# A change to a kernel

A Trainium2 kernel in Tile for eight cores. Each change is traced through the code before it is run; then its result is given, and at the end why.

## The inputs

From the reference program:

~~~python
kernel_name = 'mk_seq_postln_d1_jaxref_r8_093476'
_drawn_inputs = setup_float32
def setup_float32(seed: int=0):
    np.random.seed(seed)
    _w = jnp.asarray
    def _L0_attn_setup():
        import jax, jax.numpy as jnp
        import numpy as np
        HIDDEN = 256
        HEADS = 16
        HEAD_DIM = HIDDEN // HEADS
        NEG = -10000000000.0
        key = jax.random.key(0)
        k1, k2, k3 = jax.random.split(key, 3)
        x = jax.random.normal(k1, (2, 256, HIDDEN), dtype=jnp.float32)
        w_qkv = jax.random.normal(k2, (HIDDEN, 3 * HIDDEN), dtype=jnp.float32) / np.sqrt(HIDDEN)
        w_out = jax.random.normal(k3, (HIDDEN, HIDDEN), dtype=jnp.float32) / np.sqrt(HIDDEN)
        return {'x': x, 'w_qkv': w_qkv, 'w_out': w_out}
    _L0_attn_in = _L0_attn_setup()
    def _L0_ffn_setup():
        import jax, jax.numpy as jnp
        import numpy as np
        NUM_EXPERTS = 32
        TOP_K = 4
        HIDDEN = 256
        INTER = 96
        key = jax.random.key(0)
        k1, k2, k3, k4 = jax.random.split(key, 4)
        hidden_states = jax.random.normal(k1, (4, 64, HIDDEN), dtype=jnp.float32)
        gate = jax.random.normal(k2, (HIDDEN, NUM_EXPERTS), dtype=jnp.float32) * 0.02
        gate_up_proj = jax.random.normal(k3, (NUM_EXPERTS, HIDDEN, 2 * INTER), dtype=jnp.float32) * 0.02
        down_proj = jax.random.normal(k4, (NUM_EXPERTS, INTER, HIDDEN), dtype=jnp.float32) * 0.02
        return {'hidden_states': hidden_states, 'gate': gate, 'gate_up_proj': gate_up_proj, 'down_proj': down_proj}
    _L0_ffn_in = _L0_ffn_setup()
    _d = {'L0_attn_x': _L0_attn_in['x'], 'L0_attn_w_qkv': _L0_attn_in['w_qkv'], 'L0_attn_w_out': _L0_attn_in['w_out'], 'L0_ffn_gate': _L0_ffn_in['gate'], 'L0_ffn_gate_up_proj': _L0_ffn_in['gate_up_proj'], 'L0_ffn_down_proj': _L0_ffn_in['down_proj']}
    _x0 = _d['L0_attn_x']
    _d['L0_attn_x'] = jax.random.normal(jax.random.fold_in(jax.random.key(0), 1), (4, 512, 256), dtype=_x0.dtype)
    del _x0
    return _d
def setup_float32(seed=0):
    import zlib
    import numpy as np
    out = dict(_drawn_inputs(seed))
    spreads = {}
    factors = {'L0_ffn_gate': 8.0, 'L0_ffn_gate_up_proj': 8.0, 'L0_ffn_down_proj': 8.0}
    for name, (base, spread) in spreads.items():
        noise = np.random.default_rng([zlib.crc32(name.encode()), seed]).standard_normal(out[name].shape)
        drawn = base * np.exp(spread * noise) if base else spread * noise
        out[name] = jnp.asarray(drawn.astype(out[name].dtype))
    for name, factor in factors.items():
        out[name] = (out[name] * factor).astype(out[name].dtype)
    return out
def setup_inputs():
    return {k: jnp.asarray(v).astype(jnp.bfloat16) for k, v in setup_float32(0).items()}
~~~

## The kernel

This version passes the check below. Lines that stand in the diff are not repeated here, as marked.

~~~python
import contextlib
import ml_dtypes
import numpy as np
from concourse import bass, mybir
from concourse.masks import make_identity
from concourse.libnrt import (
    PhysicalAddress,
    get_dma_mask_from_physical,
    logical_to_physical_core_id,
)
FP32 = mybir.dt.float32
BF16 = mybir.dt.bfloat16
I32 = mybir.dt.int32
AF = mybir.ActivationFunctionType
ALU = mybir.AluOpType
AX = mybir.AxisListType
NORM_LIMIT = 39000.0
def input_shard_spec():
    return {"L0_attn_x": (("core_a", "core_b"), None, None)}
NEG = -1e30
def mask_table():
    t = np.zeros((2, 128, 384), np.float32)
    k = np.arange(128)
    r = np.arange(64)
    for p in range(2):
        m = np.where(k[:, None] <= 2 * r[None, :] + p, 0.0, NEG)
        t[p, :, 0:64] = m
        t[p, :, 64:128] = m
        for b2 in range(2):
            for kk in range(2):
                if kk < b2:
                    ok = np.ones((64, 128), bool)
                elif kk == b2:
                    ok = k[None, :] <= 2 * r[:, None] + p
                else:
                    ok = np.zeros((64, 128), bool)
                t[p, 64 * b2:64 * b2 + 64, 128 + 128 * kk:256 + 128 * kk] = np.where(ok, 0.0, NEG)
    return t.astype(ml_dtypes.bfloat16)
def gather_route(arm):
    rank = arm.logical % 8
    base = arm.logical - rank
    def phys(r):
        return logical_to_physical_core_id(base + r, arm.node_id_4, trn_type="TRN2")
    lead = phys(0)
    masks = [get_dma_mask_from_physical(phys(r), lead) for r in range(8)]
    return rank, PhysicalAddress.from_phys(lead, node_id=arm.node_id_4), masks
def kernel(tc, ins, outs):
    nc = tc.nc
    x_d = ins["L0_attn_x"]
    wqkv_d = ins["L0_attn_w_qkv"]
    wout_d = ins["L0_attn_w_out"]
    gate_d = ins["L0_ffn_gate"]
    gup_d = ins["L0_ffn_gate_up_proj"]
    dwn_d = ins["L0_ffn_down_proj"]
    out = outs[0]
    mask_d = nc.inline_tensor(mask_table())
    with contextlib.ExitStack() as st:
        cp = st.enter_context(tc.sbuf_pool(name="const", bufs=1))
        wk = st.enter_context(tc.sbuf_pool(name="work", bufs=2))
        hp = st.enter_context(tc.sbuf_pool(name="hwork", bufs=8))
        big = st.enter_context(tc.psum_pool(name="big", bufs=3))
        accp = st.enter_context(tc.psum_pool(name="accp", bufs=1))
        miscp = st.enter_context(tc.psum_pool(name="miscp", bufs=1))
        wqkvr = wqkv_d.rearrange("(p c) n -> p c n", c=2)
        xr = x_d[0].rearrange("(t p) h -> p t h", p=128)
# ... lines 66 to 79 stand in the diff
        x_loc = cp.tile([128, 2, 256], BF16, name="x_loc")
        xq = x_d[0].rearrange("(t i q) h -> q i t h", q=2, i=128)
        wgu = []
        dwn = cp.tile([128, 8, 3, 256], BF16, name="dwn")
        def load_experts(q):
            w = cp.tile([128, 2, 2, 8, 96], BF16, name=f"wgu{q}")
            for c in range(2):
                for gu in range(2):
                    nc.sync.dma_start(out=w[:, c, gu],
                                      in_=gup_d[8 * q:8 * q + 8, c::2, 96 * gu:96 * gu + 96].rearrange("e p f -> p e f"))
            wgu.append(w)
            nc.sync.dma_start(
                out=dwn[:, 2 * q:2 * q + 2],
                in_=dwn_d[8 * q:8 * q + 8].rearrange("(g a) (b j) d -> (a b) g j d", a=4, j=3),
            )
        nc.sync.dma_start(out=wout[:], in_=wout_d.rearrange("(p c) n -> p c n", c=2))
        nc.sync.dma_start(out=x_loc[:], in_=xq[bass.ds(par, 1)])
        nc.sync.dma_start(out=gate[:], in_=gate_d.rearrange("(p c) n -> p c n", c=2))
        for q in range(4):
            load_experts(q)
        warm = cp.tile([128, 512], BF16, name="warm")
        nc.vector.memset(warm[:], 0.0)
        ident = cp.tile([128, 128], BF16, name="ident")
        make_identity(nc, ident[:])
        wqk = cp.tile([128, 2, 2, 16, 32], BF16, name="wqk")
        nc.gpsimd.memset(wqk[:, :, 1, :, 16:32], 0.0)
        nc.vector.memset(wqk[:, :, 0, :, 16:32], 0.0)
        kones = cp.tile([128, 1], FP32, name="kones")
        nc.vector.reduce_sum(out=kones[:], in_=ident[:].rearrange("p (j d) -> p j d", d=32)[:, :, 16:17], axis=AX.XY)
        kfix = cp.tile([128, 1], FP32, name="kfix")
        nc.vector.tensor_scalar(out=kfix[:], in0=kones[:], scalar1=1e38, scalar2=-1e38, op0=ALU.mult, op1=ALU.add)
        nc.vector.tensor_tensor(out=kfix[:], in0=kfix[:], in1=kones[:], op=ALU.add)
        blk = cp.tile([128, 4], BF16, name="blk")
        with nc.allow_low_precision("sums of one entry"):
            nc.vector.reduce_sum(out=blk[:], in_=ident[:].rearrange("p (j d) -> p j d", d=32), axis=AX.X)
        mhalf = cp.tile([128, 1], FP32, name="mhalf")
        nc.vector.memset(mhalf[:], -0.5)
        P_A = cp.tile([128, 16, 256], BF16, name="P_A")
        P_B = cp.tile([128, 16, 512], BF16, name="P_B")
        V = cp.tile([128, 4, 16, 17], BF16, name="V")
        nc.gpsimd.memset(V[:, :, :, 16:17], 1.0)
        nc.gpsimd.memset(P_A[:, :, 0:64], 0.0)
        nc.gpsimd.memset(P_B[:, :, 0:64], 0.0)
        e4 = cp.tile([128, 32], BF16, name="e4")
        with nc.allow_low_precision("sums of one entry"):
            nc.vector.reduce_sum(out=e4[:], in_=ident[:].rearrange("p (k e) -> p e k", k=4), axis=AX.X)
        E128 = cp.tile([128, 32, 32], BF16, name="E128")
        nc.gpsimd.tensor_copy(out=E128[:], in_=e4[:, :, None].to_broadcast([128, 32, 32]))
        iota = cp.tile([128, 4, 32], mybir.dt.uint32, name="iota")
# ... lines 129 to 249 stand in the diff
                mx = fp.tile([128, 16], FP32, name="mx")
                m2 = fp.tile([128, 2], FP32, name="m2")
                sm = fp.tile([128, 2, 256], FP32, name="sm")
                for g in range(4):
                    for jp in range(2):
                        ps = big.tile([128, 2, 512], FP32, name="big")
                        for jj in range(2):
                            j = 2 * jp + jj
                            rows = slice(32 * j, 32 * j + 32)
                            nc.tensor.matmul(ps[:, jj, 0:128 * nk], lhsT=qT[rows, g, 128 * t:128 * t + 128],
                                             rhs=kT[rows, g, 0:128 * nk], start=True, stop=True, tile_position=(32 * j, 0))
                        h0 = 4 * g + 2 * jp
                        nc.vector.tensor_tensor(out=sm[:], in0=ps[:, :, 128 * nk - 256:128 * nk],
                                                in1=cmask[:, None, :].to_broadcast([128, 2, 256]), op=ALU.add)
                        nc.vector.reduce_max(out=mx[:, h0:h0 + 2], in_=sm[:], axis=AX.X)
                        if t:
                            nc.vector.reduce_max(out=m2[:], in_=ps[:, :, 0:256], axis=AX.X)
                            nc.vector.tensor_tensor(out=mx[:, h0:h0 + 2], in0=mx[:, h0:h0 + 2], in1=m2[:], op=ALU.max)
                nc.vector.tensor_scalar(out=kT[:], in0=kT[:], scalar1=kfix[:], scalar2=None, op0=ALU.max)
                nm = fp.tile([128, 16, 32], BF16, name="nm")
                nc.vector.memset(nm[:], 0.0)
                nc.vector.tensor_scalar(out=nm[:, :, 16:17], in0=mx[:, :, None], scalar1=-1.0, scalar2=None, op0=ALU.mult)
                pn = miscp.tile([128, 4, 128], BF16, name="misc")
                for g in range(4):
# ... lines 274 to 306 stand in the diff
            ve = wk.tile([128, 1], FP32, name="ve")
# ... lines 308 to 337 stand in the diff
            nc.vector.max_index(out=ix[:], in_max=mx[:], in_values=pl[:])
            ex = wk.tile([128, 4], FP32, name="ex")
            sm = wk.tile([128, 1], FP32, name="sm")
            if t:
                dm = wk.tile([128, 4], FP32, name="dm")
                nc.vector.tensor_scalar(out=dm[:], in0=mx[:, 0:4], scalar1=mx[:, 0:1], scalar2=None, op0=ALU.subtract)
                nc.gpsimd.tensor_tensor(out=ex[:], in0=econ[:], in1=dm[:], op=ALU.pow)
                nc.vector.reduce_sum(out=sm[:], in_=ex[:], axis=AX.X)
            else:
                nm = wk.tile([128, 1], FP32, name="nm1")
                nc.vector.tensor_scalar(out=nm[:], in0=mx[:, 0:1], scalar1=-1.0, scalar2=None, op0=ALU.mult)
                nc.scalar.activation(out=ex[:], in_=mx[:, 0:4], func=AF.Exp, bias=nm[:], accum_out=sm[:])
            oh = wk.tile([128, 4, 32], BF16, name="oh")
            nc.vector.tensor_tensor(out=oh[:], in0=iota[:], in1=ix[:, 0:4, None].to_broadcast([128, 4, 32]), op=ALU.is_equal)
            rsm = wk.tile([128, 1], FP32, name="rsm")
            nc.vector.reciprocal(out=rsm[:], in_=sm[:])
# ... lines 354 to 392 stand in the diff
        def gather(t):
            for arm in tc.SwitchCoreId([mybir.EngineType.Pool, mybir.EngineType.SP], n=256):
                rank, lead, masks = gather_route(arm)
                tcc.remote_dma(every[:, t, rank, :], mine[:, t, :], remote_sem=tcc.sems[t],
                               pid=lead.pnc, routing_id=lead.rid, dma_engine_mask=masks[rank])
                if rank == 0:
# ... lines 399 to 430 stand in the diff
~~~

## The check

Each version is built for the chip and then run in the instruction-level simulator with its race detector on. The run must end, and the outputs must be finite and agree with the reference within bounds. A version can fail by a data race, a semaphore race, a deadlock, NaN or inf, wrong values, a read of memory that it has not written, or a refusal by the build. The simulator fills memory that was never written with NaN and refuses most reads of bytes that still belong to an earlier tile. Tile gives a tile its slot at its first write; tiles of one tag take their slots in the order in which the code first writes them, while other ready work may be reordered; a deadlock over slots is found when the kernel is built.

## Change 1, to the kernel above

~~~diff
--- before.py
+++ after.py
@@ -66,14 +66,14 @@
         wqk_raw = cp.tile([128, 2, 2, 256], BF16, name="wqk_raw")
         x_sb = cp.tile([128, 4, 256], BF16, name="x_sb")
         wv = cp.tile([128, 2, 256], BF16, name="wv")
-        nc.sync.dma_start(out=wqk_raw[:, :, 1], in_=wqkvr[:, :, 256:512])
-        nc.scalar.dma_start(out=x_sb[:, 0:2], in_=xr[:, 0:2])
+        nc.sync.dma_start(out=x_sb[:, 0:2], in_=xr[:, 0:2])
+        nc.scalar.dma_start(out=wqk_raw[:, :, 1], in_=wqkvr[:, :, 256:512])
         nc.sync.dma_start(out=wqk_raw[:, :, 0], in_=wqkvr[:, :, 0:256])
         nc.scalar.dma_start(out=x_sb[:, 2:4], in_=xr[:, 2:4])
+        nc.sync.dma_start(out=wv[:], in_=wqkvr[:, :, 512:768])
         par = nc.sync.partition_id() % 2
         mask_all = cp.tile([128, 384], BF16, name="mask")
         nc.sync.dma_start(out=mask_all[:], in_=mask_d[bass.ds(par, 1), :, :])
-        nc.sync.dma_start(out=wv[:], in_=wqkvr[:, :, 512:768])
         cmask = mask_all[:, 128:384]
         gate = cp.tile([128, 2, 32], BF16, name="gate")
         wout = cp.tile([128, 2, 256], BF16, name="wout")
@@ -129,121 +129,118 @@
         nc.gpsimd.iota(iota[:], pattern=[[0, 4], [1, 32]], base=0, channel_multiplier=0)
         econ = cp.tile([128, 4], FP32, name="econ")
         nc.gpsimd.memset(econ[:], float(np.e))
-        pw = miscp.tile([128, 512], FP32, name="misc")
-        for i in range(6):
-            nc.tensor.matmul(pw[:], lhsT=warm[:, 0:128], rhs=warm[:], start=True, stop=True)
-        nc.vector.tensor_copy(out=wqk[:, :, 1, :, 0:16], in_=wqk_raw[:, :, 1].rearrange("p c (h d) -> p c h d", d=16))
-        nc.scalar.copy(out=wqk[:, :, 0, :, 0:16], in_=wqk_raw[:, :, 0].rearrange("p c (h d) -> p c h d", d=16))
         ppar = nc.tensor.partition_id() % 2
         xT = cp.tile([128, 2, 512], BF16, name="xT")
         kT = cp.tile([128, 4, 512], BF16, name="kT")
         qT = cp.tile([128, 4, 256], BF16, name="qT")
-        def project(hf):
-            pt = big.tile([128, 2, 1024], BF16, name="big")
+        mine = cp.tile([128, 2, 256], BF16, name="mine")
+        def keep_warm(ap, n=1):
+            for _ in range(n):
+                nc.tensor.matmul(ap, lhsT=warm[:, 0:128], rhs=warm[:, 0:ap.free_size()], start=True, stop=True)
+        def xh(hf):
+            return xT[:, :, 256 * hf:256 * hf + 256]
+        def transpose_x(hf, n):
+            pt = miscp.tile([128, 1024], BF16, name="misc")
+            if n:
+                keep_warm(pt[:].bitcast(FP32), n)
             for c in range(2):
                 for t in range(2):
-                    nc.tensor.transpose(pt[:, 0, 256 * c + 128 * t:256 * c + 128 * t + 128], x_sb[:, 2 * hf + t, c::2], ident[:])
-            xh = xT[:, :, 256 * hf:256 * hf + 256]
-            nc.vector.tensor_copy(out=xh, in_=pt[:, 0, 0:512].rearrange("p (c n) -> p c n", c=2))
+                    nc.tensor.transpose(pt[:, 256 * c + 128 * t:256 * c + 128 * t + 128], x_sb[:, 2 * hf + t, c::2], ident[:])
+            nc.vector.tensor_copy(out=xh(hf), in_=pt[:, 0:512].rearrange("p (c n) -> p c n", c=2))
+        def project(hf, gp, n, q_eng):
             pk = big.tile([128, 2, 512], FP32, name="big")
-            pk4 = pk[:].rearrange("p b (g n) -> p (b g) n", g=2)
-            for g in range(4):
+            if n:
+                keep_warm(pk[:, 0, :], n)
+            g0 = 2 * gp
+            for s in range(2):
                 for c in range(2):
-                    nc.tensor.matmul(pk4[:, g, :], lhsT=wqk[:, c, 1, 4 * g:4 * g + 4, :], rhs=xh[:, c, :],
-                                     start=(c == 0), stop=(c == 1))
-            kh = kT[:, :, 256 * hf:256 * hf + 256]
-            if hf == 0:
-                nc.vector.tensor_copy(out=kh[:, 0:2], in_=pk4[:, 0:2])
-                nc.scalar.copy(out=kh[:, 2:4], in_=pk4[:, 2:4])
+                    nc.tensor.matmul(pk[:, 0, 256 * s:256 * s + 256], lhsT=wqk[:, c, 1, 4 * (g0 + s):4 * (g0 + s) + 4, :],
+                                     rhs=xh(hf)[:, c, :], start=(c == 0), stop=(c == 1))
+            nc.vector.tensor_copy(out=kT[:, g0:g0 + 2, 256 * hf:256 * hf + 256],
+                                  in_=pk[:, 0, :].rearrange("p (g n) -> p g n", g=2))
+            for s in range(2):
+                for c in range(2):
+                    rhs = xh(hf)[:, c, :].rearrange("p (i q) -> p q i", q=2)[:, bass.ds(ppar, 1), :]
+                    nc.tensor.matmul(pk[:, 1, 128 * s:128 * s + 128], lhsT=wqk[:, c, 0, 4 * (g0 + s):4 * (g0 + s) + 4, :],
+                                     rhs=rhs, start=(c == 0), stop=(c == 1))
+            q_out = qT[:, g0:g0 + 2, 128 * hf:128 * hf + 128]
+            q_in = pk[:, 1, 0:256].rearrange("p (g n) -> p g n", g=2)
+            if q_eng == "act":
+                nc.scalar.copy(out=q_out, in_=q_in)
             else:
-                nc.vector.tensor_copy(out=kh, in_=pk4)
-            pq = big.tile([128, 2, 512], FP32, name="big")
-            pq4 = pq[:, 0, :].rearrange("p (g n) -> p g n", g=4)
-            for g in range(4):
-                for c in range(2):
-                    rhs = xh[:, c, :].rearrange("p (i q) -> p q i", q=2)[:, bass.ds(ppar, 1), :]
-                    nc.tensor.matmul(pq4[:, g, :], lhsT=wqk[:, c, 0, 4 * g:4 * g + 4, :], rhs=rhs,
-                                     start=(c == 0), stop=(c == 1))
-            qh = qT[:, :, 128 * hf:128 * hf + 128]
-            if hf == 0:
-                nc.scalar.copy(out=qh, in_=pq4)
-            else:
-                nc.vector.tensor_copy(out=qh, in_=pq4)
+                nc.vector.tensor_copy(out=q_out, in_=q_in)
+        def project_v(hf):
+            pvt = accp.tile([128, 512], FP32, name="acc")
             for t in range(2):
                 for c in range(2):
-                    nc.tensor.matmul(pq[:, 1, 256 * t:256 * t + 256], lhsT=xh[:, c, 128 * t:128 * t + 128], rhs=wv[:, c, :],
+                    nc.tensor.matmul(pvt[:, 256 * t:256 * t + 256], lhsT=xh(hf)[:, c, 128 * t:128 * t + 128], rhs=wv[:, c, :],
                                      start=(c == 0), stop=(c == 1))
-            nc.vector.tensor_copy(out=V[:, 2 * hf:2 * hf + 2, :, 0:16],
-                                  in_=pq[:, 1, :].rearrange("p (t h d) -> p t h d", t=2, d=16))
-        flags = cp.tile([1, 2], I32, name="flags")
-        mnorm = cp.tile([128, 2, 2], BF16, name="mnorm")
-        pm_sb = cp.tile([1, 2, 2], FP32, name="pm_sb")
-        def norms(hf):
-            ks = wk.tile([128, 4, 256], BF16, name="ks")
-            qs = wk.tile([128, 4, 128], BF16, name="qs")
+            nc.vector.tensor_copy(out=V[:, 2 * hf:2 * hf + 2, :, 0:16], in_=pvt[:].rearrange("p (t h d) -> p t h d", t=2, d=16))
+        flags = cp.tile([1, 1], I32, name="flags")
+        ks = cp.tile([128, 2, 4, 256], BF16, name="ks")
+        qs = cp.tile([128, 2, 4, 128], BF16, name="qs")
+        def squares(hf):
             kh = kT[:, :, 256 * hf:256 * hf + 256]
             qh = qT[:, :, 128 * hf:128 * hf + 128]
-            nc.gpsimd.tensor_tensor(out=ks[:], in0=kh, in1=kh, op=ALU.mult)
-            nc.gpsimd.tensor_tensor(out=qs[:], in0=qh, in1=qh, op=ALU.mult)
-            pn = miscp.tile([128, 12, 4], FP32, name="misc")
-            for g in range(4):
-                for t in range(2):
-                    nc.tensor.matmul(pn[:, 2 * g + t, :], lhsT=ks[:, g, 128 * t:128 * t + 128], rhs=blk[:], start=True, stop=True)
-                nc.tensor.matmul(pn[:, 8 + g, :], lhsT=qs[:, g, :], rhs=blk[:], start=True, stop=True)
+            nc.gpsimd.tensor_tensor(out=ks[:, hf], in0=kh, in1=kh, op=ALU.mult)
+            nc.gpsimd.tensor_tensor(out=qs[:, hf], in0=qh, in1=qh, op=ALU.mult)
+        def norms_1():
+            pn = miscp.tile([128, 24, 4], FP32, name="misc")
+            for hf in range(2):
+                for g in range(4):
+                    for t in range(2):
+                        nc.tensor.matmul(pn[:, 8 * hf + 2 * g + t, :], lhsT=ks[:, hf, g, 128 * t:128 * t + 128], rhs=blk[:], start=True, stop=True)
+                    nc.tensor.matmul(pn[:, 16 + 4 * hf + g, :], lhsT=qs[:, hf, g, :], rhs=blk[:], start=True, stop=True)
+            mnorm = wk.tile([128, 2], BF16, name="mnorm")
             with nc.allow_low_precision("a bound with a margin"):
-                nc.vector.reduce_max(out=mnorm[:, hf, 0:1], in_=pn[:, 0:8, :], axis=AX.XY)
-                nc.vector.reduce_max(out=mnorm[:, hf, 1:2], in_=pn[:, 8:12, :], axis=AX.XY)
-            if hf:
-                nc.vector.tensor_tensor(out=mnorm[:, 1, 0:1], in0=mnorm[:, 1, 0:1], in1=mnorm[:, 0, 0:1], op=ALU.max)
+                nc.vector.reduce_max(out=mnorm[:, 0:1], in_=pn[:, 0:16, :], axis=AX.XY)
+                nc.vector.reduce_max(out=mnorm[:, 1:2], in_=pn[:, 16:24, :], axis=AX.XY)
+            return mnorm
+        def norms_2(mnorm):
             pt = miscp.tile([1, 2, 128], FP32, name="misc")
             for i in range(2):
-                nc.tensor.matmul(pt[0:1, i, :], lhsT=mnorm[:, hf, i:i + 1], rhs=ident[:], start=True, stop=True)
-            nc.vector.reduce_max(out=pm_sb[:, hf, :], in_=pt[:], axis=AX.X)
-            nc.vector.tensor_scalar(out=flags[:, hf:hf + 1], in0=pm_sb[:, hf, 0:1], scalar1=pm_sb[:, hf, 1:2],
+                nc.tensor.matmul(pt[0:1, i, :], lhsT=mnorm[:, i:i + 1], rhs=ident[:], start=True, stop=True)
+            pm = wk.tile([1, 2], FP32, name="pm")
+            nc.vector.reduce_max(out=pm[:], in_=pt[:], axis=AX.X)
+            nc.vector.tensor_scalar(out=flags[:], in0=pm[:, 0:1], scalar1=pm[:, 1:2],
                                     scalar2=NORM_LIMIT, op0=ALU.mult, op1=ALU.is_gt)
-        mine = cp.tile([128, 2, 256], BF16, name="mine")
-        def scores_A():
-            for gp in range(2):
-                for jp in range(2):
-                    ps = big.tile([128, 2, 512], FP32, name="big")
+        def scores_A(gp, jp):
+            ps = big.tile([128, 2, 512], FP32, name="big")
+            for jj in range(2):
+                nc.tensor.matmul(ps[:, jj, 0:384].rearrange("p (s k) -> p s k", s=2)[:, :, 0:128], lhsT=ident[:],
+                                 rhs=mask_all[:, None, 0:128].to_broadcast([128, 2, 128]),
+                                 start=True, stop=False, skip_group_check=True)
+            for s in range(2):
+                g = 2 * gp + s
+                lo = 192 * s
+                for w0, k0, q0, n in ((64, 0, 0, 128), (0, 128, 64, 64)):
                     for jj in range(2):
-                        nc.tensor.matmul(ps[:, jj, 0:384].rearrange("p (s k) -> p s k", s=2)[:, :, 0:128], lhsT=ident[:],
-                                         rhs=mask_all[:, None, 0:128].to_broadcast([128, 2, 128]),
-                                         start=True, stop=False, skip_group_check=True)
-                    for s in range(2):
-                        g = 2 * gp + s
-                        for jj in range(2):
-                            j = 2 * jp + jj
-                            lo = 192 * s
-                            rows = slice(32 * j, 32 * j + 32)
-                            nc.tensor.matmul(ps[:, jj, lo + 64:lo + 192], lhsT=kT[rows, g, 0:128], rhs=qT[rows, g, 0:128],
-                                             start=False, stop=True, tile_position=(32 * j, 0),
-                                             skip_group_check=True)
-                            nc.tensor.matmul(ps[:, jj, lo:lo + 64], lhsT=kT[rows, g, 128:256], rhs=qT[rows, g, 64:128],
-                                             start=False, stop=True, tile_position=(32 * j, 0),
-                                             skip_group_check=True)
-                    dst = P_A[:].rearrange("p (gp s jp jj) k -> p gp jp jj s k", gp=2, s=2, jp=2)[:, gp, jp, :, :, 64:256]
-                    nc.scalar.activation(out=dst, in_=ps[:, :, 0:384].rearrange("p b (s k) -> p b s k", s=2),
-                                         func=AF.Exp, scale=0.25)
-        def scores_B():
-            for g in range(4):
-                for jp in range(2):
-                    ps = big.tile([128, 2, 512], FP32, name="big")
-                    for jj in range(2):
-                        nc.tensor.matmul(ps[:, jj, :].rearrange("p (n k) -> p n k", k=64)[:, 0:6:5, :], lhsT=ident[:],
-                                         rhs=mask_all[:, 0:128].rearrange("p (n k) -> p n k", k=64),
-                                         start=True, stop=False, skip_group_check=True)
-                    for kt in range(4):
-                        for jj in range(2):
-                            j = 2 * jp + jj
-                            rows = slice(32 * j, 32 * j + 32)
-                            n = 64 if kt == 3 else 128
-                            o0 = 0 if kt == 3 else 64 + 128 * kt
-                            nc.tensor.matmul(ps[:, jj, o0:o0 + n], lhsT=kT[rows, g, 128 * kt:128 * kt + 128],
-                                             rhs=qT[rows, g, 256 - n:256], start=False, stop=True,
-                                             tile_position=(32 * j, 0), skip_group_check=True)
-                    h0 = 4 * g + 2 * jp
-                    nc.scalar.activation(out=P_B[:, h0:h0 + 2, 64:512], in_=ps[:, :, 0:448], func=AF.Exp, scale=0.25)
+                        j = 2 * jp + jj
+                        rows = slice(32 * j, 32 * j + 32)
+                        nc.tensor.matmul(ps[:, jj, lo + w0:lo + w0 + n], lhsT=kT[rows, g, k0:k0 + 128], rhs=qT[rows, g, q0:q0 + n],
+                                         start=False, stop=True, tile_position=(32 * j, 0), skip_group_check=True)
+            dst = P_A[:].rearrange("p (gp s jp jj) k -> p gp jp jj s k", gp=2, s=2, jp=2)[:, gp, jp, :, :, 64:256]
+            nc.scalar.activation(out=dst, in_=ps[:, :, 0:384].rearrange("p b (s k) -> p b s k", s=2),
+                                 func=AF.Exp, scale=0.25)
+        def scores_B(g, jp, n):
+            ps = big.tile([128, 2, 512], FP32, name="big")
+            if n:
+                keep_warm(ps[:, 0, :], n)
+            for jj in range(2):
+                nc.tensor.matmul(ps[:, jj, :].rearrange("p (n k) -> p n k", k=64)[:, 0:6:5, :], lhsT=ident[:],
+                                 rhs=mask_all[:, 0:128].rearrange("p (n k) -> p n k", k=64),
+                                 start=True, stop=False, skip_group_check=True)
+            for kt in range(4):
+                for jj in range(2):
+                    j = 2 * jp + jj
+                    rows = slice(32 * j, 32 * j + 32)
+                    nq = 64 if kt == 3 else 128
+                    o0 = 0 if kt == 3 else 64 + 128 * kt
+                    nc.tensor.matmul(ps[:, jj, o0:o0 + nq], lhsT=kT[rows, g, 128 * kt:128 * kt + 128],
+                                     rhs=qT[rows, g, 256 - nq:256], start=False, stop=True,
+                                     tile_position=(32 * j, 0), skip_group_check=True)
+            h0 = 4 * g + 2 * jp
+            nc.scalar.activation(out=P_B[:, h0:h0 + 2, 64:512], in_=ps[:, :, 0:448], func=AF.Exp, scale=0.25)
         def subtract_max(t):
             nk = 4 if t else 2
             with tc.sbuf_pool(name=f"fb{t}", bufs=1) as fp:
@@ -274,33 +271,35 @@
                     nc.tensor.transpose(pn[:, g, :], nm[:, 4 * g:4 * g + 4, :].rearrange("p h d -> p (h d)"), ident[:])
                 qh = qT[:, :, 128 * t:128 * t + 128]
                 nc.vector.tensor_tensor(out=qh, in0=qh, in1=pn[:], op=ALU.add)
-        def pv(t, po):
+        def pv(t, po, heads):
             P = P_B if t else P_A
             nk = 4 if t else 2
-            for h in range(16):
+            for h in heads:
                 for kt in range(nk):
                     z = 0 if kt == nk - 1 else 128 + 128 * kt
                     nc.tensor.matmul(po[:, h, :], lhsT=P[:, h, z:z + 128], rhs=V[:, kt, h, :],
                                      start=(kt == 0), stop=(kt == nk - 1))
-        def attend(t, po):
+        def normalise(t, po):
             rc = wk.tile([128, 16, 1], FP32, name="rc")
             nc.vector.reciprocal(out=rc[:], in_=po[:, :, 16:17])
             at = wk.tile([128, 16, 16], BF16, name="at")
             nc.vector.tensor_tensor(out=at[:], in0=po[:, :, 0:16], in1=rc[:].to_broadcast([128, 16, 16]), op=ALU.mult)
+            return at
+        def transpose_attn(at):
             ptr = miscp.tile([128, 2, 128], BF16, name="misc")
             atf = at[:].rearrange("p h d -> p (h d)")
             for c in range(2):
                 nc.tensor.transpose(ptr[:, c, :], atf[:, c::2], ident[:])
             aT = wk.tile([128, 2, 128], BF16, name="aT")
             nc.vector.tensor_copy(out=aT[:], in_=ptr[:])
-            py = accp.tile([128, 256], FP32, name="acc")
-            nc.tensor.matmul(py[:], lhsT=ident[:], rhs=x_loc[:, t, :], start=True, stop=False)
+            return aT
+        def out_project(t, aT, py):
+            nc.tensor.matmul(py, lhsT=ident[:], rhs=x_loc[:, t, :], start=True, stop=False)
             for c in range(2):
-                nc.tensor.matmul(py[:], lhsT=aT[:, c, :], rhs=wout[:, c, :], start=False, stop=(c == 1))
-            return py
+                nc.tensor.matmul(py, lhsT=aT[:, c, :], rhs=wout[:, c, :], start=False, stop=(c == 1))
         def ln(py):
             stt = wk.tile([128, 6], FP32, name="stt")
-            nc.vector.bn_stats(out=stt[:], in_=py[:])
+            nc.vector.bn_stats(out=stt[:], in_=py)
             mv = wk.tile([128, 2], FP32, name="mv")
             nc.vector.bn_aggr(out=mv[:], in_=stt[:])
             rs = wk.tile([128, 1], FP32, name="rs")
@@ -308,30 +307,26 @@
             nc.vector.tensor_scalar(out=ve[:], in0=mv[:, 1:2], scalar1=1e-5, scalar2=None, op0=ALU.add)
             nc.gpsimd.tensor_tensor(out=rs[:], in0=ve[:], in1=mhalf[:], op=ALU.pow)
             return mv, rs
-        def mid(t, py):
+        def norm1(t, py):
             mv, rs = ln(py)
             hl = wk.tile([128, 2, 256], BF16, name="hl")
-            nc.vector.tensor_scalar(out=hl[:, 0, :], in0=py[:], scalar1=mv[:, 0:1], scalar2=rs[:], op0=ALU.subtract, op1=ALU.mult)
+            nc.vector.tensor_scalar(out=hl[:, 0, :], in0=py, scalar1=mv[:, 0:1], scalar2=rs[:], op0=ALU.subtract, op1=ALU.mult)
             x1 = wk.tile([128, 256], FP32, name="x1")
-            if t:
-                nmr = wk.tile([128, 1], FP32, name="nmr")
-                nc.vector.tensor_scalar(out=nmr[:], in0=mv[:, 0:1], scalar1=rs[:], scalar2=-1.0, op0=ALU.mult, op1=ALU.mult)
-                nc.scalar.activation(out=x1[:], in_=py[:], func=AF.Identity, bias=nmr[:], scale=rs[:])
-            else:
-                nc.vector.tensor_scalar(out=x1[:], in0=py[:], scalar1=mv[:, 0:1], scalar2=rs[:], op0=ALU.subtract, op1=ALU.mult)
+            nc.vector.tensor_scalar(out=x1[:], in0=py, scalar1=mv[:, 0:1], scalar2=rs[:], op0=ALU.subtract, op1=ALU.mult)
             nc.vector.tensor_tensor(out=hl[:, 1, :], in0=x1[:], in1=hl[:, 0, :], op=ALU.subtract)
-            hT = wk.tile([128, 2, 2, 128], BF16, name="hT")
-            for s in range(2):
-                ptr = miscp.tile([128, 2, 128], BF16, name="misc")
-                for c in range(2):
-                    nc.tensor.transpose(ptr[:, c, :], hl[:, s, c::2], ident[:])
-                nc.vector.tensor_copy(out=hT[:, s], in_=ptr[:])
+            return hl
+        def transpose_h(hl, hT, s):
+            ptr = miscp.tile([128, 2, 128], BF16, name="misc")
+            for c in range(2):
+                nc.tensor.transpose(ptr[:, c, :], hl[:, s, c::2], ident[:])
+            nc.vector.tensor_copy(out=hT[:, s], in_=ptr[:])
+        def logits(hT):
             pl = miscp.tile([128, 32], FP32, name="misc")
             for s in range(2):
                 for c in range(2):
                     nc.tensor.matmul(pl[:], lhsT=hT[:, s, c, :], rhs=gate[:, c, :], start=(s + c == 0), stop=(s + c == 2))
-            return hl, hT, pl
-        def route(t, pl):
+            return pl
+        def route_1(t, pl):
             mx = wk.tile([128, 8], FP32, name="mx")
             nc.vector.max(out=mx[:], in_=pl[:])
             ix = wk.tile([128, 8], mybir.dt.uint32, name="ix")
@@ -354,39 +349,47 @@
             ow = wk.tile([128, 4, 32], BF16, name="ow")
             nc.vector.scalar_tensor_tensor(out=ow[:], in0=oh[:], scalar=rsm[:], in1=ex[:, :, None].to_broadcast([128, 4, 32]),
                                            op0=ALU.mult, op1=ALU.mult)
+            return ow
+        def route_2(ow):
             ptt = miscp.tile([128, 128], BF16, name="misc")
             nc.tensor.transpose(ptt[:], ow[:].rearrange("p k e -> p (k e)"), ident[:])
             rT = wk.tile([128, 128], BF16, name="rT")
             nc.vector.tensor_copy(out=rT[:], in_=ptt[:])
-            R = wk.tile([128, 8, 128], BF16, name="R")
-            for hf in range(2):
-                pr = miscp.tile([128, 4, 128], FP32, name="misc")
-                for eg in range(4):
-                    nc.tensor.matmul(pr[:, eg, :], lhsT=E128[:, 16 * hf + 4 * eg:16 * hf + 4 * eg + 4, :], rhs=rT[:], start=True, stop=True)
-                nc.vector.tensor_copy(out=R[:, 4 * hf:4 * hf + 4, :], in_=pr[:])
-            return R
-        def moe(t, hl, hT, R):
-            po = accp.tile([128, 256], FP32, name="acc")
+            return rT
+        def route_3(rT, R, hf):
+            pr = miscp.tile([128, 4, 128], FP32, name="misc")
+            for eg in range(4):
+                nc.tensor.matmul(pr[:, eg, :], lhsT=E128[:, 16 * hf + 4 * eg:16 * hf + 4 * eg + 4, :], rhs=rT[:], start=True, stop=True)
+            nc.vector.tensor_copy(out=R[:, 4 * hf:4 * hf + 4, :], in_=pr[:])
+        def residual(po, hl):
             for s in range(2):
                 nc.tensor.matmul(po[:], lhsT=ident[:], rhs=hl[:, s, :], start=(s == 0), stop=False)
-            for eg in range(8):
-                pg = big.tile([128, 2, 512], FP32, name="big")
-                for gu in range(2):
-                    for j in range(3):
-                        for c in range(2):
-                            w = wgu[eg // 2][:, c, gu, 4 * (eg % 2):4 * (eg % 2) + 4, :].rearrange("p a f -> p (a f)")[:, j::3]
-                            nc.tensor.matmul(pg[:, gu, 128 * j:128 * j + 128], lhsT=w, rhs=hT[:, 0, c, :],
-                                             start=(c == 0), stop=(c == 1))
-                s = hp.tile([128, 384], BF16, name="s")
-                nc.scalar.activation(out=s[:], in_=pg[:, 0, 0:384], func=AF.Silu)
-                h1 = hp.tile([128, 384], BF16, name="h1")
-                nc.vector.tensor_tensor(out=h1[:], in0=s[:], in1=pg[:, 1, 0:384], op=ALU.mult)
-                h2 = hp.tile([128, 3, 128], BF16, name="h2")
-                nc.vector.tensor_tensor(out=h2[:], in0=h1[:].rearrange("p (j n) -> p j n", j=3),
-                                        in1=R[:, eg:eg + 1, :].to_broadcast([128, 3, 128]), op=ALU.mult)
+        def gate_up(hT, eg):
+            pg = big.tile([128, 2, 512], FP32, name="big")
+            for gu in range(2):
                 for j in range(3):
-                    nc.tensor.matmul(po[:], lhsT=h2[:, j, :], rhs=dwn[:, eg, j, :], start=False, stop=(eg == 7 and j == 2))
-            mv, rs = ln(po)
+                    for c in range(2):
+                        w = wgu[eg // 2][:, c, gu, 4 * (eg % 2):4 * (eg % 2) + 4, :].rearrange("p a f -> p (a f)")[:, j::3]
+                        nc.tensor.matmul(pg[:, gu, 128 * j:128 * j + 128], lhsT=w, rhs=hT[:, 0, c, :],
+                                         start=(c == 0), stop=(c == 1))
+            return pg
+        def act_1(pg):
+            s = hp.tile([128, 384], BF16, name="s")
+            nc.scalar.activation(out=s[:], in_=pg[:, 0, 0:384], func=AF.Silu)
+            h1 = hp.tile([128, 384], BF16, name="h1")
+            nc.vector.tensor_tensor(out=h1[:], in0=s[:], in1=pg[:, 1, 0:384], op=ALU.mult)
+            return h1
+        def act_2(h1, R, eg):
+            h2 = hp.tile([128, 3, 128], BF16, name="h2")
+            eng = nc.gpsimd if eg % 2 else nc.vector
+            eng.tensor_tensor(out=h2[:], in0=h1[:].rearrange("p (j n) -> p j n", j=3),
+                              in1=R[:, eg:eg + 1, :].to_broadcast([128, 3, 128]), op=ALU.mult)
+            return h2
+        def down(po, h2, eg):
+            for j in range(3):
+                nc.tensor.matmul(po[:], lhsT=h2[:, j, :], rhs=dwn[:, eg, j, :], start=False, stop=(eg == 7 and j == 2))
+        def norm2(t, po):
+            mv, rs = ln(po[:])
             nc.vector.tensor_scalar(out=mine[:, t, :], in0=po[:], scalar1=mv[:, 0:1], scalar2=rs[:], op0=ALU.subtract, op1=ALU.mult)
         every = cp.tile([128, 2, 8, 256], BF16, name="every")
         tcc = st.enter_context(tc.collective(replica_groups=[list(range(8))], shared_outs=[every[:]], sems=2))
@@ -399,32 +402,143 @@
                     tcc.wait_inc(tcc.sems[t], sum(m.bit_count() for m in masks), acquire=[every[:, t]])
                     o = out[:, 256 * t:256 * t + 256, :].rearrange("n (i p) h -> i n (p h)", p=2)
                     nc.sync.dma_start(out=o, in_=every[:, t, :, :].rearrange("i (n p) h -> i n (p h)", p=2))
-        project(0)
-        norms(0)
-        scores_A()
-        po_a = accp.tile([128, 16, 17], FP32, name="acc")
-        pv(0, po_a)
-        project(1)
-        fa = nc.values_load(flags[0:1, 0:1], min_val=0, max_val=1)
-        with tc.If(fa > 0):
-            subtract_max(0)
-            scores_A()
-            pv(0, po_a)
-        ya = attend(0, po_a)
-        hl_a, hT_a, pl_a = mid(0, ya)
-        scores_B()
-        R_a = route(0, pl_a)
-        norms(1)
-        fb = nc.values_load(flags[0:1, 1:2], min_val=0, max_val=1)
-        with tc.If(fb > 0):
-            subtract_max(1)
-            scores_B()
-        po_b = accp.tile([128, 16, 17], FP32, name="acc")
-        pv(1, po_b)
-        yb = attend(1, po_b)
-        hl_b, hT_b, pl_b = mid(1, yb)
-        R_b = route(1, pl_b)
-        moe(0, hl_a, hT_a, R_a)
-        gather(0)
-        moe(1, hl_b, hT_b, R_b)
-        gather(1)
+        def emit():
+            transpose_x(0, 6)
+            nc.vector.tensor_copy(out=wqk[:, :, 1, :, 0:16], in_=wqk_raw[:, :, 1].rearrange("p c (h d) -> p c h d", d=16))
+            nc.scalar.copy(out=wqk[:, :, 0, :, 0:16], in_=wqk_raw[:, :, 0].rearrange("p c (h d) -> p c h d", d=16))
+            project(0, 0, 2, "act")
+            project(0, 1, 0, "act")
+            transpose_x(1, 0)
+            scores_A(0, 0)
+            scores_A(0, 1)
+            squares(0)
+            project(1, 0, 0, "dve")
+            project_v(0)
+            scores_A(1, 0)
+            scores_A(1, 1)
+            project(1, 1, 0, "dve")
+            project_v(1)
+            squares(1)
+            po_a = accp.tile([128, 16, 17], FP32, name="acc")
+            pv(0, po_a, range(8))
+            scores_B(0, 0, 0)
+            pv(0, po_a, range(8, 16))
+            at = normalise(0, po_a)
+            scores_B(0, 1, 0)
+            aT = transpose_attn(at)
+            scores_B(1, 0, 1)
+            py_a = accp.tile([128, 256], FP32, name="acc")
+            out_project(0, aT, py_a[:])
+            hl_a = norm1(0, py_a[:])
+            scores_B(1, 1, 1)
+            scores_B(2, 0, 1)
+            hT_a = wk.tile([128, 2, 2, 128], BF16, name="hT")
+            transpose_h(hl_a, hT_a, 0)
+            transpose_h(hl_a, hT_a, 1)
+            pl_a = logits(hT_a)
+            scores_B(2, 1, 1)
+            mnorm = norms_1()
+            norms_2(mnorm)
+            ow_a = route_1(0, pl_a)
+            flag = nc.values_load(flags[0:1, 0:1], min_val=0, max_val=1)
+            with tc.If(flag > 0):
+                subtract_max(0)
+                for gp in range(2):
+                    for jp in range(2):
+                        scores_A(gp, jp)
+                po_f = accp.tile([128, 16, 17], FP32, name="acc")
+                pv(0, po_f, range(16))
+                aT_f = transpose_attn(normalise(0, po_f))
+                py_f = accp.tile([128, 256], FP32, name="acc")
+                out_project(0, aT_f, py_f[:])
+                hl_f = norm1(0, py_f[:])
+                nc.vector.tensor_copy(out=hl_a[:], in_=hl_f[:])
+                transpose_h(hl_a, hT_a, 0)
+                transpose_h(hl_a, hT_a, 1)
+                pl_f = logits(hT_a)
+                ow_f = route_1(0, pl_f)
+                nc.vector.tensor_copy(out=ow_a[:], in_=ow_f[:])
+            scores_B(3, 0, 1)
+            rT_a = route_2(ow_a)
+            scores_B(3, 1, 1)
+            R_a = wk.tile([128, 8, 128], BF16, name="R")
+            route_3(rT_a, R_a, 0)
+            route_3(rT_a, R_a, 1)
+            with tc.If(flag > 0):
+                subtract_max(1)
+                for g in range(4):
+                    for jp in range(2):
+                        scores_B(g, jp, 0)
+            po_m = accp.tile([128, 256], FP32, name="acc")
+            residual(po_m, hl_a)
+            h1 = {}
+            h2 = {}
+            def G(t, eg):
+                h1[t, eg] = act_1(gate_up(hT[t], eg))
+            def S(t, eg):
+                h2[t, eg] = act_2(h1[t, eg], R[t], eg)
+            hT = {0: hT_a}
+            R = {0: R_a}
+            G(0, 0)
+            G(0, 1)
+            po_b = big.tile([128, 2, 512], FP32, name="big")
+            pob = po_b[:, 0, 0:272].rearrange("p (h d) -> p h d", d=17)
+            pv(1, pob, range(16))
+            at = normalise(1, pob)
+            S(0, 0)
+            G(0, 2)
+            aT = transpose_attn(at)
+            down(po_m, h2[0, 0], 0)
+            S(0, 1)
+            out_project(1, aT, po_b[:, 1, 0:256])
+            G(0, 3)
+            hl_b = norm1(1, po_b[:, 1, 0:256])
+            down(po_m, h2[0, 1], 1)
+            S(0, 2)
+            G(0, 4)
+            down(po_m, h2[0, 2], 2)
+            hT_b = wk.tile([128, 2, 2, 128], BF16, name="hT")
+            transpose_h(hl_b, hT_b, 0)
+            transpose_h(hl_b, hT_b, 1)
+            hT[1] = hT_b
+            S(0, 3)
+            G(0, 5)
+            down(po_m, h2[0, 3], 3)
+            pl_b = logits(hT_b)
+            ow_b = route_1(1, pl_b)
+            S(0, 4)
+            G(0, 6)
+            down(po_m, h2[0, 4], 4)
+            S(0, 5)
+            G(0, 7)
+            down(po_m, h2[0, 5], 5)
+            rT_b = route_2(ow_b)
+            S(0, 6)
+            G(1, 0)
+            R_b = wk.tile([128, 8, 128], BF16, name="R")
+            R[1] = R_b
+            route_3(rT_b, R_b, 0)
+            down(po_m, h2[0, 6], 6)
+            S(0, 7)
+            G(1, 1)
+            route_3(rT_b, R_b, 1)
+            down(po_m, h2[0, 7], 7)
+            S(1, 0)
+            G(1, 2)
+            norm2(0, po_m)
+            gather(0)
+            po_n = miscp.tile([128, 256], FP32, name="misc")
+            residual(po_n, hl_b)
+            down(po_n, h2[1, 0], 0)
+            S(1, 1)
+            for eg in range(3, 8):
+                G(1, eg)
+                down(po_n, h2[1, eg - 2], eg - 2)
+                S(1, eg - 1)
+            down(po_n, h2[1, 6], 6)
+            S(1, 7)
+            down(po_n, h2[1, 7], 7)
+            norm2(1, po_n)
+            gather(1)
+        with tc.manual_schedule():
+            emit()
~~~

### Trace

1. Hunks, in the diff's order.
- DMA: `x_sb[:, 0:2]` and `wqk_raw[:, :, 1]` swap queues; `wv` moves before `mask_all`.
- Projection: the one-shot `project` becomes `transpose_x`, `project(hf, gp, …)` and `project_v`, using tags `misc`, `big` and `acc`. Warm-up matmuls go into live tiles.
- Norms: `squares`, `norms_1` and `norms_2`, with one flag and two `misc` tiles.
- Scores: one `big` tile per call.
- Attention tail: `normalise`, `transpose_attn`, `out_project`, `norm1`, `transpose_h`, `logits`.
- Routing: `route_1`, `route_2`, `route_3`. MoE: `gate_up`, `act_1`, `act_2`, `down`, `norm2`.
- Main: `emit()` interleaves everything, inside `with tc.manual_schedule()`.

2. Loads. The bytes moved are the same and each tile has its own `cp` slot with one writer. `par` is defined before `mask_d[bass.ds(par, 1)…]`. `wv` needs no `par`, so moving it up is harmless.

3. PSUM space. `big` has 3 slots of [128,2,512] FP32, which is 4 KiB or two banks each, so six banks. `acc` and `misc` hold one bank each: `pvt` 2 KiB, `po_a` 1088 B, `pt` [128,1024] BF16 2 KiB. Eight banks in all, the full PSUM. The important fact is that `misc` and `acc` have exactly one slot each.

4. Warm-up in live tiles. `keep_warm(pt[:].bitcast(FP32), 6)` covers 512 columns and reads `warm[:, 0:512]`. Do leftovers survive? `transpose_x` then overwrites columns 0:512 in BF16, exactly what the copy reads. In `project`, the warm matmul fills bank 0 of `pk`; the real matmuls start with `start=(c == 0)`, which overwrites. In `scores_B` the mask matmul with `start=True` clears the bank's bits, so later `start=False` writes overwrite old columns. `warm` is zeroed. Nothing stale remains.

5. Score layout. In `scores_A`, s=0 has lo=0: columns 64:192 take k 0:128 and q 0:128, and columns 0:64 take k 128:256 and q 64:128. For s=1 lo=192, ending at 384. The mask covers 0:128 of each half with `start=True`, once per bank. The add order changes, but the columns do not. `scores_B` with kt=0,1,2 writes 64:192, 192:320 and 320:448, and kt=3 writes 0:64, as before.

6. Accumulation groups. In `project`, bank 0 holds s=0 and s=1 groups, each finished before the next start, so a later clear costs nothing. The q groups go to bank 1. `po_b` puts `pv` in bank 0 and `out_project` in bank 1, so the second start spares the first. `po_n` accumulates alone in `misc`, and `po_m` alone in `acc`.

7. `acc` order: `pvt`, `pvt`, `po_a`, `py_a`, (`po_f`, `py_f`), `po_m`. The first write of `py_a` is in `out_project(0, aT, …)`, after `normalise(0, po_a)` has been issued. `norm1(0, py_a[:])` precedes `po_f`. Every last reader stands before the next writer.

8. `big` order. Score and `pg` tiles are read inside the function that writes them or by the following `act_1`. `po_b` lives across `G(0, 2)` and `G(0, 3)`; with three slots those use the others, and `G(0, 4)` comes after `norm1(1, po_b…)`. This tag cannot block.

9. `misc` order, with the single slot: `transpose_x(0)`, `transpose_x(1)`, `transpose_attn`, two `transpose_h`, `pl`, then what? The printed lines are:
`pl_a = logits(hT_a)`
`scores_B(2, 1, 1)`
`mnorm = norms_1()`
`norms_2(mnorm)`
`ow_a = route_1(0, pl_a)`.
`logits` allocates `pl = miscp.tile([128, 32], FP32, name="misc")` and writes it. `norms_1` then allocates `pn` from the same tag and writes it by matmul, while the readers of `pl_a`, `nc.vector.max(out=mx[:], in_=pl[:])` and `max_index(… in_values=pl[:])`, come only in `route_1`, after both norm functions.

10. Can that order run? The slot of `pl_a` becomes free after its last accessor, `max_index` on VectorE. So the first matmul of `pn` on TensorE waits for that `max_index`. In written order VectorE meets, before it, `reduce_max(out=mnorm[:, 0:1], in_=pn[:, 0:16, :])`, which waits for the `pn` matmuls. The Trainium skill's PSUM page makes the VectorE queue strict FIFO, so `max` cannot overtake the `reduce_max`. The cycle is: `pn` matmul waits for `max_index`; `max_index` stands behind `reduce_max`; `reduce_max` waits for the `pn` matmul.

11. Might a scheduler lift `route_1` ahead? Its `max` needs only `pl_a`, so free reordering could place it first and free the slot. But the whole of `emit()` stands under `tc.manual_schedule()`, whose name and use (a hand-interleaved order) say that the written order is kept. Its body is not printed; this is the one uncertain link. The old code had `route(0, pl_a)` before `norms(1)`, so it had no such crossing.

12. Remaining `misc` uses. `norms_2` reads its `pt` at once. `pl_b = logits(hT_b)` is followed directly by `route_1(1, pl_b)`. `route_2` and `route_3` copy out at once. `po_n` is the last `misc` tile. Only `pl_a` is crossed.

13. `wk` tags with two slots: `hl_a`, `hl_f`, `hl_b`; `hl_f` ends inside the If, so `hl_b` finds a slot. `hT`, `R`, `ow` and `rT` behave likewise. `hp` has 8 slots per tag; `h1[1, 0]` comes after `S(0, 0)` was issued, so those rotate.

14. Operands. `act_2` on GpSimd takes `h1`, `R` and `h2`, all SBUF, so the PSUM ban is respected. `pm` and `flags` are written before `values_load`. `ks` and `qs` are written by `squares(0)` and `squares(1)` before `norms_1`. In the fallback, `hl_a` and `ow_a` are rewritten before their later readers.

15. Weighing. Values, banks and operands hold up. The one fault is the `misc` crossing of step 9: the only slot is asked for by `pn` while `pl_a` still has unissued readers behind `pn`'s own readers. With the written order kept, this is a cycle on every run, and one over slots is found when the kernel is built. The forecast is a deadlock, with the doubt resting on how strictly the manual schedule fixes order.

Verdict before the run: it deadlocks (chance of passing: 14 in 100).

### Result

The version deadlocked.

~~~text
concourse.bass_interp.DeadlockException: Deadlock detected!
Tile misc_483 (needed by I-484, InstMatmult from kernel.py::192) is waiting for a slot of tag 'misc' (without tag= or offset=, a tile's tag is its name) of pool 'miscp' (bufs=1); all of that tag's slots are held by misc_465.
If the tiles on a line above must be live at the same time, raise bufs= for their tag or give some of them another tag.
Core 0, ins I-485, InstMatmult from kernel.py::192 deadlocked waiting for instruction I-484, InstMatmult from kernel.py::192 to start in instruction I-485
Core 0, ins I-486, InstMatmult from kernel.py::193 deadlocked waiting for instruction I-485, InstMatmult from kernel.py::192 to start in instruction I-486
Core 0, ins I-486, InstMatmult from kernel.py::193 deadlocked waiting for instruction I-484, InstMatmult from kernel.py::192 to start in instruction I-486
Core 0, ins I-487, InstMatmult from kernel.py::192 deadlocked waiting for instruction I-484, InstMatmult from kernel.py::192 to start in instruction I-487
Core 0, ins I-487, InstMatmult from kernel.py::192 deadlocked waiting for instruction I-486, InstMatmult from kernel.py::193 to start in instruction I-487
Core 0, ins I-488, InstMatmult from kernel.py::192 deadlocked waiting for instruction I-486, InstMatmult from kernel.py::193 to start in instruction I-488
Core 0, ins I-488, InstMatmult from kernel.py::192 deadlocked waiting for instruction I-487, InstMatmult from kernels/tile_own_3
~~~

## Trying a fix

Steps 9 and 10 found it: misc_465 is the `pl` tile of `logits`, misc_483 is the `pn` tile of `norms_1`, and I-484 on line 192 is its first matmul, the others queuing behind it. `route_1(0, pl_a)` must come before `norms_1()`. The message is cut off.

~~~diff
--- before.py
+++ after.py
@@ -438,7 +438,7 @@
             pl_a = logits(hT_a)
             scores_B(2, 1, 1)
+            ow_a = route_1(0, pl_a)
             mnorm = norms_1()
             norms_2(mnorm)
-            ow_a = route_1(0, pl_a)
             flag = nc.values_load(flags[0:1, 0:1], min_val=0, max_val=1)
             with tc.If(flag > 0):
~~~

Both readers of `pl_a` now stand before the first write of `pn`, so the single `misc` slot is free for it. `route_1` needs nothing from the norms, and `ow_a` still exists before the If. No tile is added and PSUM stays at eight banks. The other `misc`, `acc` and `big` uses rotate in written order. What remains is a second fault, hidden so far, in the If blocks or in `gather(0)` under the manual schedule. Chance of passing: 82 in 100.

The patched version passed the check.

The run confirms that the crossing of `pl_a` and `pn` was the only fault that the check met; the patched version was not run on a chip. The patch cures it by moving one call. It gives up a part of the written interleaving: the whole of `route_1(0, pl_a)` now stands ahead of the norm functions, though only its two reads of `pl_a` had to move. No other printed place needs mending.

## Why change 1 failed

A tile needs a free slot of its tag at its first write, and the slot is free only after the last use of the tile that holds it. The check's text gives the first half, and the message shows the slot still held by `pl_a`. Under `tc.manual_schedule()` that last use must also stand ahead of anything on its own engine that waits for the new tile. The printed part of the message does not reach VectorE; that half of the cycle is read from the written order. Before the change, `R_a = route(0, pl_a)` stood ahead of `norms(1)`, with the same single slot.

On a chip. The build stops while the instructions are being ordered, so no program exists and nothing reaches a chip.

The trace in hindsight. The forecast was right, by the real cause. Steps 9 and 10 decided it.

Step 2 is false in "each tile has its own `cp` slot with one writer": `x_sb` is filled by two DMAs, `wqk_raw` by two, and `dwn` and each `wgu` tile by four, on disjoint slices, so its conclusion stands.

Step 11 rested on a guess, that `tc.manual_schedule()` keeps the written order; the result bears it out, since a free scheduler could have run `max` first. Step 12's claim that only `pl_a` crosses agrees with the patched version, which moves one call and passes.

To carry over. When a change fixes the instruction order by hand and splits helpers apart, list the tiles of each tag in written order, helper bodies included, and find for each the later tile that needs its slot: with one slot, the next tile of the tag. Check that every use of the earlier tile stands, on its own engine, ahead of anything that waits for the first write of that later tile. Placing every use before that first write in the written order is the simple way to meet this.
